# A change to a kernel

A Trainium2 kernel in raw Bass. Each change is traced through the code before it is run; then its result is given, and at the end why.

## The inputs

From the reference program:

~~~python
kernel_name = 'mk_xattn_seq_d1_seqx_r2_56a0f2'
~~~

The reference program's inputs, by name, type and shape:

~~~text
x: float32 [16, 256, 512]
ctx_1024: float32 [16, 256, 512]
L0_xattn_Wk: float32 [512, 512]
L0_xattn_bk: float32 [512]
L0_xattn_Wv: float32 [512, 512]
L0_xattn_bv: float32 [512]
L0_xattn_Wo: float32 [512, 512]
L0_xattn_bo: float32 [512]
L0_xattn_gammas: float32 [16, 1, 1]
L0_xattn_ln1_w: float32 [512]
L0_xattn_ln1_b: float32 [512]
L0_xattn_W1: float32 [2048, 512]
L0_xattn_b1: float32 [2048]
L0_xattn_W2: float32 [512, 2048]
L0_xattn_b2: float32 [512]
L0_xattn_ln2_w: float32 [512]
L0_xattn_ln2_b: float32 [512]
~~~

## The kernel

This version passes the check below. Parts that the changes do not touch are left out, as marked.

~~~python
from contextlib import ExitStack
import concourse.bass as bass
from concourse import mybir
F32 = mybir.dt.float32
F32R = mybir.dt.float32r
I32 = mybir.dt.int32
ALU = mybir.AluOpType
ACT = mybir.ActivationFunctionType
AX_X = mybir.AxisListType.X
P = 128
NEG = -1e32
EPS_LN = 1e-5
R_MAX = 132.54745276195996
R_TINY = 1e-30
def build(nc, x_rows, x_t, ctx_t, wk, bk, wv, bv, wo, bo, gammas, ln1_w, ln1_b,
          w1, b1, w2, b2, ln2_w, ln2_b, out):
    B, S, D = x_rows.shape
    H = gammas.shape[0]
    F = b1.shape[1] * P
    DK = D // H
    KT = D // P
    RT = S // P
    NQ = D // P
    HQ = P // DK
    FT = F // P
    SCALE = 1.0 / float(DK) ** 0.5
    assert RT == 2 and HQ == 4 and NQ == 4
    LATE, EARLY = S, P
    SPAN = LATE + EARLY
    BLK = SPAN + 2
    QW = HQ * BLK
    GR = 512
    GT = GR // P
    NG = B * S // GR
    x1_dram = nc.dram_tensor("x1_rows", (B * S, D), F32, kind="Internal").ap()
    x1_by_batch = x1_dram.rearrange("(b t p) n -> b p t n", b=B, p=P)
    x1_by_group = x1_dram.rearrange("(g t p) n -> g p t n", g=NG, p=P)
    x_by_batch = x_rows.rearrange("b (t p) n -> b p t n", p=P)
    out_by_group = out.rearrange("b s n -> (b s) n").rearrange("(g t p) n -> g p t n", g=NG, p=P)
    with ExitStack() as whole:
        def sem(name):
            return whole.enter_context(nc.semaphore(name))
        def tensor(stack, name, shape, dt=F32):
            return stack.enter_context(nc.sbuf_tensor(name, shape, dt))
        bank = [whole.enter_context(nc.psum_tensor(f"bank{i}", [P, 512], F32)) for i in range(8)]
        ident = tensor(whole, "ident", [P, P])
        half = tensor(whole, "minus_half", [P, GT])
        tiny = tensor(whole, "tiny", [P, 1])
        ph1 = ExitStack()
        wk_hi, wk_lo, wv_hi, wv_lo, wo_hi, wo_lo = (
            tensor(ph1, n, [P, KT, D], F32R) for n in ("wk_hi", "wk_lo", "wv_hi", "wv_lo", "wo_hi", "wo_lo"))
        x_raw = tensor(ph1, "x_raw", [P, KT, S])
        c_raw = tensor(ph1, "c_raw", [P, KT, S])
        x_hi, x_lo, c_hi, c_lo = (tensor(ph1, n, [P, KT, S], F32R) for n in ("x_hi", "x_lo", "c_hi", "c_lo"))
        qk_parts = tensor(ph1, "qk_parts", [P, 2, 4, S], F32R)
        q_alone = tensor(ph1, "q_alone", [P, 2, 2, HQ, S], F32R)
        v_sb = tensor(ph1, "v_sb", [P, 2, RT, D])
        s_sb = tensor(ph1, "s_sb", [P, NQ, HQ, SPAN])
        w_sb = tensor(ph1, "w_sb", [P, NQ, QW])
        p_sb = tensor(ph1, "p_sb", [P, HQ, SPAN])
        pt_sb = tensor(ph1, "pt_sb", [P, 2, HQ, SPAN])
        zi_wide = tensor(ph1, "zi_wide", [P, 2, HQ, DK])
        cc_sb = tensor(ph1, "cc_sb", [P, 2, S])
        cc_hi = tensor(ph1, "cc_hi", [P, NQ, S], F32R)
        cc_lo = tensor(ph1, "cc_lo", [P, NQ, S], F32R)
        xrow = tensor(ph1, "xrow", [P, RT, D])
        u_sb = tensor(ph1, "u_sb", [P, RT, D])
        bv_bc, bo_bc, l1w_bc, l1b_bc = (tensor(ph1, n, [P, D]) for n in ("bv_bc", "bo_bc", "l1w_bc", "l1b_bc"))
        bk_col = tensor(ph1, "bk_col", [P, NQ])
        dist = tensor(ph1, "dist", [P, S])
        mask = tensor(ph1, "mask", [P, S])
        carry = tensor(ph1, "carry", [P, QW])
        g_in = tensor(ph1, "g_in", [P, H])
        gamma2 = tensor(ph1, "gamma2", [P, H, 2])
        m1, nm1, zi, gz, m2, nm2, z2 = (
            tensor(ph1, n, [P, NQ, HQ, 2]) for n in ("m1", "nm1", "zi", "gz", "m2", "nm2", "z2"))
        bn1 = tensor(ph1, "bn1", [P, RT, 6])
        iota_i = cc_sb[:, 0].bitcast(I32)
        g_tmp = cc_sb[:, 1, 0:8 * H].rearrange("p (n h) -> p n h", n=8)
        mv1 = tensor(ph1, "mv1", [P, RT, 2])
        rstd1 = tensor(ph1, "rstd1", [P, RT])
        ph1.close()
        w1_hi, w1_lo = (tensor(whole, n, [P, FT, KT, P], F32R) for n in ("w1_hi", "w1_lo"))
        w2_hi, w2_lo = (tensor(whole, n, [P, FT, D], F32R) for n in ("w2_hi", "w2_lo"))
        w_raw = tensor(whole, "w_raw", [P, 2, 2, 512])
        x1 = tensor(whole, "x1", [P, 2, GT, D])
        xt_hi, xt_lo = (tensor(whole, n, [P, KT, GR], F32R) for n in ("xt_hi", "xt_lo"))
        h_sb = tensor(whole, "h_sb", [P, 2, GR])
        h_hi, h_lo = (tensor(whole, n, [P, 2, GR], F32R) for n in ("h_hi", "h_lo"))
        y_sb = tensor(whole, "y_sb", [P, GT, D])
        b2_bc, l2w_bc, l2b_bc = (tensor(whole, n, [P, D]) for n in ("b2_bc", "l2w_bc", "l2b_bc"))
        b1_col = tensor(whole, "b1_col", [P, FT])
        bn2 = tensor(whole, "bn2", [P, GT, 6])
        mv2 = tensor(whole, "mv2", [P, GT, 2])
        rstd2 = tensor(whole, "rstd2", [P, GT])
        wraw_in = sem("wraw_in")
        cons_in = sem("cons_in")
        const_ok = sem("const_ok")
        w_hi_ok = sem("w_hi_ok")
        w_lo_ok = sem("w_lo_ok")
        gam_act = sem("gam_act")
        gam_dve = sem("gam_dve")
        xraw_in = sem("xraw_in")
# ... lines 104 to 114 left out
        s_mm = sem("s_mm")
# ... lines 116 to 128 left out
        p_ok = sem("p_ok")
# ... lines 130 to 135 left out
        cc_ok = sem("cc_ok")
# ... lines 137 to 139 left out
        u_ok = sem("u_ok")
# ... lines 141 to 147 left out
        x1_out = sem("x1_out")
        ffw_in = [sem(f"ffw_in{n}") for n in range(2)]
        ffw_hi_ok = sem("ffw_hi_ok")
        ffw_lo_ok = sem("ffw_lo_ok")
        ffc_in = sem("ffc_in")
        x1_in = [sem(f"x1_in{n}") for n in range(2)]
        xt_mm = sem("xt_mm")
        xt_hi_ok = sem("xt_hi_ok")
        xt_lo_ok = sem("xt_lo_ok")
        h_mm = sem("h_mm")
        h_ok = sem("h_ok")
# ... lines 159 to 172 left out
        y_bank, h_bank, xt_bank = bank[0:4], bank[4:6], bank[6:8]
# ... lines 174 to 176 left out
        def three_passes(pe, dst, a_hi, a_lo, b_hi, b_lo, start, stop):
            nc.tensor.matmul(dst, a_hi, b_hi, start=start, stop=False)
            nc.tensor.matmul(dst, a_hi, b_lo, start=False, stop=False)
            return nc.tensor.matmul(dst, a_lo, b_hi, start=False, stop=stop)
# ... lines 181 to 190 left out
        def over_groups(engine, group):
            group(0, 0, True, False)
            with engine.Fori(1, NG // 2) as j:
                group(j * 2 - 1, 1, False, False)
                group(j * 2, 0, False, False)
            group(NG - 1, 1, False, True)
        carried = sem("carried")
        def alone(engine):
            engine.sem_inc(carried)
        block = whole.enter_context(nc.Block())
        @block.sync
        def _(sp):
            for n, w in enumerate((wk, wv, wo)):
                sp.dma_start(s_sb_flat(s_sb)[:, n * KT * D:(n + 1) * KT * D],
                             w.rearrange("p k n -> p (k n)")).then_inc(wraw_in, 16)
            sp.dma_start(x_raw[:], x_t[0]).then_inc(xraw_in, 16)
            sp.dma_start(c_raw[:], ctx_t[0]).then_inc(craw_in, 16)
            for dst, src in ((bv_bc, bv), (bo_bc, bo), (l1w_bc, ln1_w), (l1b_bc, ln1_b), (g_in, gammas)):
                sp.dma_start(dst[:], src.partition_broadcast(P)).then_inc(cons_in, 16)
            sp.dma_start(bk_col[:], bk).then_inc(cons_in, 16)
            sp.dma_start(xrow[:], x_by_batch[0]).then_inc(xrow_in, 16)
            def inputs(i):
                sp.wait_ge(xc_lo_ok, 2 * i)
# ... lines 214 to 216 left out
            def queries(i, c):
                sp.wait_ge(qk_lo_ok, NQ * i + c + 1)
                for h in range(HQ):
                    rows = slice(DK * h, DK * h + DK)
                    sp.dma_start(q_alone[rows, c % 2, :, h].bitcast(F32),
                                 qk_parts[rows, c % 2, 0:2].bitcast(F32)).then_inc(q_in[c % 2], 16)
            def rows_of(i):
                sp.wait_ge(u_ok, RT * i)
                alone(sp)
                sp.dma_start(xrow[:], x_by_batch[i]).then_inc(xrow_in, 16)
            def step(i, slot, now, last, older, ahead, load):
                if now:
                    queries(i, 1)
                    queries(i, 2)
                    queries(i, 3)
                if load:
                    inputs(i + 2)
                if older and last:
                    rows_of(i - 1)
                if ahead:
                    queries(i + 1, 0)
                if older:
                    sp.wait_ge(x1_ok, i - 1)
                    alone(sp)
                    sp.dma_start(x1_by_batch[i - 2], u_sb[:]).then_inc(x1_out, 16)
            inputs(1)
            sp.wait_ge(const_ok, CONSTS)
            queries(0, 0)
            over_batches(sp, step)
            sp.wait_ge(x1_out, 16 * B)
            for dst, src in ((b2_bc, b2), (l2w_bc, ln2_w), (l2b_bc, ln2_b)):
                sp.dma_start(dst[:], src.partition_broadcast(P)).then_inc(ffc_in, 16)
            sp.dma_start(b1_col[:], b1).then_inc(ffc_in, 16)
            sp.dma_start(x1[:, 0], x1_by_group[0]).then_inc(x1_in[0], 16)
            for f in range(FT):
                if f >= 2:
                    sp.wait_ge(ffw_hi_ok, 2 * (f - 1))
                    sp.wait_ge(ffw_lo_ok, 2 * (f - 1))
                sp.dma_start(w_raw[:, f % 2, 0], w1[:, f].rearrange("p k m -> p (k m)")).then_inc(ffw_in[f % 2], 16)
                sp.dma_start(w_raw[:, f % 2, 1], w2[:, f]).then_inc(ffw_in[f % 2], 16)
                if f == 4:
                    sp.dma_start(x1[:, 1], x1_by_group[1]).then_inc(x1_in[1], 16)
            def group(g, slot, more):
                sp.wait_ge(out_ok, GT * g + GT)
                alone(sp)
                sp.dma_start(out_by_group[g], y_sb[:]).then_inc(out_st, 16)
                if more:
                    sp.dma_start(x1[:, slot], x1_by_group[g + 2]).then_inc(x1_in[slot], 16)
# ... lines 265 to 271 left out
            sp.wait_ge(out_st, 16 * (NG - 1 + GT))
        @block.tensor
        def _(pe):
            def project_rows(i, t, now):
                if now and t == 0:
                    pe.wait_ge(v_ok, RT * i + 2)
                elif now:
                    pe.wait_ge(qk_lo_ok, NQ * i + 4)
                else:
                    pe.wait_ge(u_ok, RT * (i - 3) + t + 1)
                if t == 0:
                    pe.wait_ge(cc_lo_ok, NQ * (i - 2) + NQ)
                rows = slice(P * t, P * t + P)
                for k in range(KT):
                    mm = three_passes(pe, pj_bank[t][:], cc_hi[:, k, rows], cc_lo[:, k, rows],
                                      wo_hi[:, k], wo_lo[:, k], k == 0, k == KT - 1)
                mm.then_inc(wo_mm, 1)
            def values(i, t):
                pe.wait_ge(qk_lo_ok, NQ * i + 2 + t)
                rows = slice(P * t, P * t + P)
                for k in range(KT):
                    mm = three_passes(pe, pj_bank[1 - t][:], c_hi[:, k, rows], c_lo[:, k, rows],
                                      wv_hi[:, k], wv_lo[:, k], k == 0, k == KT - 1)
                mm.then_inc(v_mm, 1)
# ... lines 296 to 363 left out
            def step(i, slot, now, last, older, ahead, load):
                if now:
                    scores(i, 0, (2, 3))
                if older:
                    attend_quad(i - 2, slot, 3)
                if now:
                    queries_keys(i, 2, older)
                    values(i, 0)
                if last:
# ... lines 373 to 403 left out
                    queries_keys(i + 1, 1, older)
                if ahead:
                    scores(i + 1, 0, (0, 1))
            pe.wait_ge(w_hi_ok, 3)
            pe.wait_ge(w_lo_ok, 3)
            pe.wait_ge(const_ok, CONSTS)
            queries_keys(0, 0, False)
            queries_keys(0, 1, False)
            scores(0, 0, (0, 1))
            over_batches(pe, step)
            def turn_rows(g, slot, ks, first):
                for k in ks:
                    if k == 0:
                        pe.wait_ge(x1_in[slot], group_bytes(g, slot))
                    if first and k < 2:
                        pe.wait_ge(x1_out, 16 * B)
                    else:
                        pe.wait_ge(xt_hi_ok, KT * g + k - 1)
                        pe.wait_ge(xt_lo_ok, KT * g + k - 1)
                    for t in range(GT):
                        mm = nc.tensor.transpose(xt_bank[k % 2][:, P * t:P * t + P],
                                                 x1[:, slot, t, P * k:P * k + P], ident[:])
                    mm.then_inc(xt_mm, 1)
            def hidden(g, f, first):
                if f == 0:
                    pe.wait_ge(xt_hi_ok, KT * g + KT)
                    pe.wait_ge(xt_lo_ok, KT * g + KT)
                if f >= 2 or not first:
                    pe.wait_ge(h_ok, FT * g + f - 1)
                if first:
                    pe.wait_ge(ffw_hi_ok, 2 * f + 2)
                    pe.wait_ge(ffw_lo_ok, 2 * f + 2)
                for k in range(KT):
                    mm = three_passes(pe, h_bank[f % 2][:], w1_hi[:, f, k], w1_lo[:, f, k],
                                      xt_hi[:, k], xt_lo[:, k], k == 0, k == KT - 1)
                mm.then_inc(h_mm, 1)
            def add_hidden(g, f, first):
                pe.wait_ge(h_hi_ok, FT * g + f + 1)
                pe.wait_ge(h_lo_ok, FT * g + f + 1)
                for t in range(GT):
                    if f == 0 and not first:
                        pe.wait_ge(y_ok, GT * (g - 1) + t + 1)
                    rows = slice(P * t, P * t + P)
                    mm = three_passes(pe, y_bank[t][:], h_hi[:, f % 2, rows], h_lo[:, f % 2, rows],
                                      w2_hi[:, f], w2_lo[:, f], f == 0, f == FT - 1)
                mm.then_inc(y_step, 1)
            def group(g, slot, first, last):
                for f in range(FT):
                    hidden(g, f, first)
                    if f == FT - 1 and not last:
                        turn_rows(g + 1, 1 - slot, (0, 1), False)
                    if f >= 1:
                        add_hidden(g, f - 1, first)
                if not last:
                    turn_rows(g + 1, 1 - slot, (2, 3), False)
                add_hidden(g, FT - 1, first)
            turn_rows(0, 0, range(KT), True)
            over_groups(pe, group)
        @block.scalar
        def _(act):
            act.wait_ge(gam_dve, 1)
            nc.scalar.activation(g_tmp[:, 1], g_tmp[:, 0], ACT.Exp).then_inc(gam_act, 1)
            act.wait_ge(const_ok, CONSTS)
            act.wait_ge(cons_in, 16 * 6)
            def qk_high(i, c):
                act.wait_ge(qk_mm, NQ * i + c + 1)
                if c >= 2:
                    act.wait_ge(s_mm, 16 * i + HQ * (c - 1))
                elif not (isinstance(i, int) and i == 0):
                    act.wait_ge(s_mm, 16 * (i - 1) + HQ * (c + 3))
                nc.scalar.activation(qk_parts[:, c % 2, 0:4:2], pj_bank[c % 2][:].rearrange("p (n s) -> p n s", n=2),
                                     ACT.Identity, bias=bk_col[:, c:c + 1]).then_inc(qk_hi_ok, 1)
# ... lines 476 to 544 left out
                        qk_high(i, 2)
                    if last:
                        turned(i - 1, c)
            qk_high(0, 0)
            qk_high(0, 1)
            over_batches(act, step)
            act.wait_ge(x1_out, 16 * B)
            act.wait_ge(ffc_in, 16 * 4)
            def rows_high(g, first):
                for k in range(KT):
                    act.wait_ge(xt_mm, KT * g + k + 1)
                    if k == 0 and not first:
                        act.wait_ge(h_mm, FT * g)
                    nc.scalar.copy(xt_hi[:, k], xt_bank[k % 2][:]).then_inc(xt_hi_ok, 1)
            def group(g, slot, first, last):
                for f in range(FT):
                    act.wait_ge(h_mm, FT * g + f + 1)
# ... lines 562 to 568 left out
                    nc.scalar.copy(h_hi[:, f % 2], h_sb[:, f % 2]).then_inc(h_hi_ok, 1)
                if not last:
                    rows_high(g + 1, False)
            rows_high(0, True)
            over_groups(act, group)
        @block.vector
        def _(dve):
            for n, hi in enumerate((wk_hi, wv_hi, wo_hi)):
                dve.wait_ge(wraw_in, 16 * 3)
                nc.vector.tensor_copy(hi[:].rearrange("p k n -> p (k n)"),
                                      s_sb_flat(s_sb)[:, n * KT * D:(n + 1) * KT * D]).then_inc(w_hi_ok, 1)
            def split_inputs(i, done):
                dve.wait_ge(xraw_in, 16 * i + 16)
                dve.wait_ge(craw_in, 16 * i + 16)
                if done:
                    dve.wait_ge(qk_mm, NQ * i)
                    dve.wait_ge(v_mm, RT * i)
                nc.vector.tensor_copy(x_hi[:], x_raw[:]).then_inc(xc_hi_ok, 1)
                nc.vector.tensor_copy(c_hi[:], c_raw[:]).then_inc(xc_hi_ok, 1)
            split_inputs(0, False)
            dve.wait_ge(cons_in, 16 * 6)
            chain = [0]
            def then(ins):
                chain[0] += 1
                ins.then_inc(gam_dve, 1)
                dve.wait_ge(gam_dve, chain[0])
# ... lines 595 to 607 left out
            for t in range(2):
                then(nc.vector.tensor_tensor(gamma2[:, :, t], sp, sp, ALU.mult))
            dve.wait_ge(const_ok, CONSTS)
            dve.wait_ge(w_lo_ok, 3)
            def qk_low(i, c):
                dve.wait_ge(qk_hi_ok, NQ * i + c + 1)
                src = pj_bank[c % 2][:].rearrange("p (n s) -> p n s", n=2)
                nc.vector.scalar_tensor_tensor(qk_parts[:, c % 2, 1:4:2], src, bk_col[:, c:c + 1],
                                               qk_parts[:, c % 2, 0:4:2].bitcast(F32), ALU.add,
                                               ALU.subtract).then_inc(qk_lo_ok, 1)
            def value_rows(i, slot, t, older):
                if older and t == 0:
                    dve.wait_ge(av_mm, NQ * (i - 2) + NQ)
                dve.wait_ge(v_mm, RT * i + t + 1)
                nc.vector.tensor_tensor(v_sb[:, slot, t], pj_bank[1 - t][:], bv_bc[:], ALU.add).then_inc(v_ok, 1)
# ... lines 623 to 648 left out
            def decay(i, c):
                dve.wait_ge(t_ok, NQ * i + c + 1)
                dve.wait_ge(gz_ok, NQ * i + c + 1)
                for h in range(HQ):
                    for t in range(2):
                        a, z = head_block(c, h, t == 0)
                        r = nc.vector.tensor_scalar(w_sb[:, c, a:z], w_sb[:, c, a:z], gz[:, c, h, t:t + 1],
                                                    R_MAX, ALU.mult, ALU.min)
                r.then_inc(r_ok, 1)
# ... lines 658 to 695 left out
            def normalise(i):
                dve.wait_ge(rstd1_ok, i + 1)
                for t in range(RT):
                    nc.vector.tensor_scalar(u_sb[:, t], u_sb[:, t], mv1[:, t, 0:1], rstd1[:, t:t + 1],
                                            ALU.subtract, ALU.mult).then_inc(norm1_ok, 1)
            def step(i, slot, now, last, older, ahead, load):
                if now:
                    mask_scores(i, 0, (0, 1))
                if older:
                    concat(i - 2, 2)
# ... lines 706 to 712 left out
                    qk_low(i, 2)
                if older:
                    concat(i - 2, 3)
                if now:
                    value_rows(i, slot, 0, older)
                if last:
                    decay(i - 1, 3)
                    totals(i - 1, 0)
                if now:
                    mask_scores(i, 1, range(HQ))
                    value_rows(i, slot, 1, older)
                    running_sums(i, 0)
                    qk_low(i, 3)
# ... lines 726 to 762 left out
                    decay(i, 2)
                if older:
                    normalise(i - 2)
                if now:
                    decayed_scores(i, 0)
            qk_low(0, 0)
            over_batches(dve, step)
            dve.wait_ge(x1_out, 16 * B)
            dve.wait_ge(ffc_in, 16 * 4)
            def weights_high(f):
                dve.wait_ge(ffw_in[f % 2], 32 * (f // 2 + 1))
                nc.vector.tensor_copy(w1_hi[:, f].rearrange("p k m -> p (k m)"), w_raw[:, f % 2, 0]).then_inc(ffw_hi_ok, 1)
                nc.vector.tensor_copy(w2_hi[:, f], w_raw[:, f % 2, 1]).then_inc(ffw_hi_ok, 1)
            def rows_low(g):
                for k in range(KT):
                    dve.wait_ge(xt_hi_ok, KT * g + k + 1)
                    nc.vector.tensor_tensor(xt_lo[:, k], xt_bank[k % 2][:], xt_hi[:, k].bitcast(F32),
                                            ALU.subtract).then_inc(xt_lo_ok, 1)
            def group_moments(g):
                for t in range(GT):
                    dve.wait_ge(y_ok, GT * g + t + 1)
                    nc.vector.bn_stats(bn2[:, t], y_sb[:, t]).then_inc(bn2_ok, 1)
                for t in range(GT):
                    dve.wait_ge(bn2_ok, GT * g + t + 1)
                    alone(dve)
                    nc.vector.bn_aggr(mv2[:, t], bn2[:, t]).then_inc(mv2_ok, 1)
# ... lines 789 to 792 left out
                                            ALU.subtract, ALU.mult).then_inc(norm2_ok, 1)
            def group(g, slot, first, last):
                for f in range(FT):
                    if first and f + 2 < FT:
                        weights_high(f + 2)
                    dve.wait_ge(h_hi_ok, FT * g + f + 1)
                    nc.vector.tensor_tensor(h_lo[:, f % 2], h_sb[:, f % 2], h_hi[:, f % 2].bitcast(F32),
                                            ALU.subtract).then_inc(h_lo_ok, 1)
# ... lines 801 to 812 left out
                if last:
                    group_moments(g)
                    group_normalise(g)
            weights_high(0)
            weights_high(1)
            rows_low(0)
            over_groups(dve, group)
        @block.gpsimd
        def _(pool):
# ... lines 822 to 833 left out
                                    pattern=[[-1, P]], channel_multiplier=1).then_inc(const_ok, 1)
            nc.gpsimd.memset(carry[:].rearrange("p (h w) -> p h w", h=HQ)[:, :, 0:LATE + 2:LATE + 1],
                             0.0).then_inc(const_ok, 1)
            for n, (hi, lo) in enumerate(((wk_hi, wk_lo), (wv_hi, wv_lo), (wo_hi, wo_lo))):
                pool.wait_ge(w_hi_ok, n + 1)
                nc.gpsimd.tensor_tensor(lo[:].rearrange("p k n -> p (k n)"),
                                        s_sb_flat(s_sb)[:, n * KT * D:(n + 1) * KT * D],
                                        hi[:].rearrange("p k n -> p (k n)").bitcast(F32),
                                        ALU.subtract).then_inc(w_lo_ok, 1)
            def split_inputs(i):
                for n, (raw, hi, lo) in enumerate(((x_raw, x_hi, x_lo), (c_raw, c_hi, c_lo))):
                    pool.wait_ge(xc_hi_ok, 2 * i + n + 1)
                    nc.gpsimd.tensor_tensor(lo[:], raw[:], hi[:].bitcast(F32), ALU.subtract).then_inc(xc_lo_ok, 1)
            split_inputs(0)
            pool.wait_ge(const_ok, CONSTS)
            pool.wait_ge(cons_in, 16 * 6)
            def add_bias(i):
                pool.wait_ge(xrow_in, 16 * i + 16)
                nc.gpsimd.tensor_tensor(xrow[:], xrow[:], bo_bc[:].unsqueeze(1).broadcast_to([P, RT, D]),
                                        ALU.add).then_inc(xb_ok, 1)
# ... lines 854 to 883 left out
            def step(i, slot, now, last, older, ahead, load):
# ... lines 885 to 887 left out
                    split_concat(i - 2, 2)
                    split_concat(i - 2, 3)
                    add_bias(i - 2)
                if now:
                    times_distance(i, 0)
                if last:
                    split_concat(i - 1, 0)
# ... lines 895 to 903 left out
                    deviation(i - 2)
                    scale_shift(i - 2)
            over_batches(pool, step)
            pool.wait_ge(x1_out, 16 * B)
            pool.wait_ge(ffc_in, 16 * 4)
            def weights_low(f):
                pool.wait_ge(ffw_hi_ok, 2 * f + 2)
                nc.gpsimd.tensor_tensor(w1_lo[:, f].rearrange("p k m -> p (k m)"), w_raw[:, f % 2, 0],
                                        w1_hi[:, f].rearrange("p k m -> p (k m)").bitcast(F32),
                                        ALU.subtract).then_inc(ffw_lo_ok, 1)
                nc.gpsimd.tensor_tensor(w2_lo[:, f], w_raw[:, f % 2, 1], w2_hi[:, f].bitcast(F32),
                                        ALU.subtract).then_inc(ffw_lo_ok, 1)
            def group_norm(g):
                pool.wait_ge(mv2_ok, GT * g + GT)
                alone(pool)
# ... lines 919 to 925 left out
                    nc.gpsimd.tensor_tensor(y_sb[:, t], y_sb[:, t], l2b_bc[:], ALU.add).then_inc(out_ok, 1)
            def group(g, slot, first, last):
                if first:
                    for f in range(2, FT):
                        weights_low(f)
                else:
                    group_norm(g - 1)
                pool.wait_ge(xt_mm, KT * g + KT)
                nc.gpsimd.tensor_tensor(x1[:, slot], x1[:, slot], b2_bc[:].unsqueeze(1).broadcast_to([P, GT, D]),
                                        ALU.add).then_inc(xb2_ok, 1)
                if last:
                    group_norm(g)
            weights_low(0)
            weights_low(1)
            over_groups(pool, group)
CONSTS = 11
def s_sb_flat(s_sb):
    return s_sb[:].rearrange("p c h w -> p (c h w)")
def group_bytes(g, slot):
    return 16 * (g // 2 + 1) if isinstance(g, int) else 8 * (g - slot) + 16
def kernel(**inputs):
# ... lines 947 to 951 left out
    B, S, D = x.shape
    F = a["b1"].shape[0]
# ... lines 954 to 968 left out
    aps = [nc.dram_tensor(k, v.shape, mybir.dt.from_np(v.dtype), kind="ExternalInput").ap()
           for k, v in arrays.items()]
    out = nc.dram_tensor("out", (B, S, D), F32, kind="ExternalOutput").ap()
# ... lines 972 to 975 left out
~~~

## The check

Each version is built for the chip and then run in the instruction-level simulator with its race detector on. The run must end, and the outputs must be finite and agree with the reference within bounds. A version can fail by a data race, a semaphore race, a deadlock, NaN or inf, wrong values, a read of memory that it has not written, or a refusal by the build. The simulator fills memory that was never written with NaN and refuses most reads of bytes that still belong to an earlier tile.

## Change 1, to the kernel above

~~~diff
--- before.py
+++ after.py
@@ -47,16 +47,20 @@
         half = tensor(whole, "minus_half", [P, GT])
         tiny = tensor(whole, "tiny", [P, 1])
         ph1 = ExitStack()
-        wk_hi, wk_lo, wv_hi, wv_lo, wo_hi, wo_lo = (
-            tensor(ph1, n, [P, KT, D], F32R) for n in ("wk_hi", "wk_lo", "wv_hi", "wv_lo", "wo_hi", "wo_lo"))
+        wk_hi, wk_lo, wv_hi, wv_lo = (tensor(ph1, n, [P, KT, D], F32R) for n in ("wk_hi", "wk_lo", "wv_hi", "wv_lo"))
         x_raw = tensor(ph1, "x_raw", [P, KT, S])
         c_raw = tensor(ph1, "c_raw", [P, KT, S])
         x_hi, x_lo, c_hi, c_lo = (tensor(ph1, n, [P, KT, S], F32R) for n in ("x_hi", "x_lo", "c_hi", "c_lo"))
         qk_parts = tensor(ph1, "qk_parts", [P, 2, 4, S], F32R)
         q_alone = tensor(ph1, "q_alone", [P, 2, 2, HQ, S], F32R)
-        v_sb = tensor(ph1, "v_sb", [P, 2, RT, D])
+        mask = tensor(ph1, "mask", [P, S])
+        dist = tensor(ph1, "dist", [P, S])
+        carry = tensor(ph1, "carry", [P, QW])
+        bv_bc = tensor(ph1, "bv_bc", [P, D])
         s_sb = tensor(ph1, "s_sb", [P, NQ, HQ, SPAN])
         w_sb = tensor(ph1, "w_sb", [P, NQ, QW])
+        wo_hi, wo_lo = (tensor(ph1, n, [P, KT, D], F32R) for n in ("wo_hi", "wo_lo"))
+        v_sb = tensor(ph1, "v_sb", [P, 2, RT, D])
         p_sb = tensor(ph1, "p_sb", [P, HQ, SPAN])
         pt_sb = tensor(ph1, "pt_sb", [P, 2, HQ, SPAN])
         zi_wide = tensor(ph1, "zi_wide", [P, 2, HQ, DK])
@@ -65,38 +69,37 @@
         cc_lo = tensor(ph1, "cc_lo", [P, NQ, S], F32R)
         xrow = tensor(ph1, "xrow", [P, RT, D])
         u_sb = tensor(ph1, "u_sb", [P, RT, D])
-        bv_bc, bo_bc, l1w_bc, l1b_bc = (tensor(ph1, n, [P, D]) for n in ("bv_bc", "bo_bc", "l1w_bc", "l1b_bc"))
+        bo_bc, l1w_bc, l1b_bc = (tensor(ph1, n, [P, D]) for n in ("bo_bc", "l1w_bc", "l1b_bc"))
         bk_col = tensor(ph1, "bk_col", [P, NQ])
-        dist = tensor(ph1, "dist", [P, S])
-        mask = tensor(ph1, "mask", [P, S])
-        carry = tensor(ph1, "carry", [P, QW])
         g_in = tensor(ph1, "g_in", [P, H])
         gamma2 = tensor(ph1, "gamma2", [P, H, 2])
         m1, nm1, zi, gz, m2, nm2, z2 = (
             tensor(ph1, n, [P, NQ, HQ, 2]) for n in ("m1", "nm1", "zi", "gz", "m2", "nm2", "z2"))
         bn1 = tensor(ph1, "bn1", [P, RT, 6])
+        mv1 = tensor(ph1, "mv1", [P, RT, 2])
+        rstd1 = tensor(ph1, "rstd1", [P, RT])
         iota_i = cc_sb[:, 0].bitcast(I32)
         g_tmp = cc_sb[:, 1, 0:8 * H].rearrange("p (n h) -> p n h", n=8)
-        mv1 = tensor(ph1, "mv1", [P, RT, 2])
-        rstd1 = tensor(ph1, "rstd1", [P, RT])
         ph1.close()
-        w1_hi, w1_lo = (tensor(whole, n, [P, FT, KT, P], F32R) for n in ("w1_hi", "w1_lo"))
-        w2_hi, w2_lo = (tensor(whole, n, [P, FT, D], F32R) for n in ("w2_hi", "w2_lo"))
         w_raw = tensor(whole, "w_raw", [P, 2, 2, 512])
         x1 = tensor(whole, "x1", [P, 2, GT, D])
         xt_hi, xt_lo = (tensor(whole, n, [P, KT, GR], F32R) for n in ("xt_hi", "xt_lo"))
         h_sb = tensor(whole, "h_sb", [P, 2, GR])
         h_hi, h_lo = (tensor(whole, n, [P, 2, GR], F32R) for n in ("h_hi", "h_lo"))
-        y_sb = tensor(whole, "y_sb", [P, GT, D])
         b2_bc, l2w_bc, l2b_bc = (tensor(whole, n, [P, D]) for n in ("b2_bc", "l2w_bc", "l2b_bc"))
         b1_col = tensor(whole, "b1_col", [P, FT])
         bn2 = tensor(whole, "bn2", [P, GT, 6])
         mv2 = tensor(whole, "mv2", [P, GT, 2])
         rstd2 = tensor(whole, "rstd2", [P, GT])
-        wraw_in = sem("wraw_in")
+        ffw = tensor(whole, "ffw", [P, FT, 4, 512], F32R)
+        y_sb = tensor(whole, "y_sb", [P, GT, D])
+        EARLY_TILES = 8
+        wraw_in = [sem(f"{n}_raw_in") for n in ("wk", "wv", "wo")]
+        col_in = sem("col_in")
         cons_in = sem("cons_in")
         const_ok = sem("const_ok")
         w_hi_ok = sem("w_hi_ok")
+        wk_lo_ok = sem("wk_lo_ok")
         w_lo_ok = sem("w_lo_ok")
         gam_act = sem("gam_act")
         gam_dve = sem("gam_dve")
@@ -200,14 +203,19 @@
         block = whole.enter_context(nc.Block())
         @block.sync
         def _(sp):
-            for n, w in enumerate((wk, wv, wo)):
+            def raw_weight(n, w):
                 sp.dma_start(s_sb_flat(s_sb)[:, n * KT * D:(n + 1) * KT * D],
-                             w.rearrange("p k n -> p (k n)")).then_inc(wraw_in, 16)
+                             w.rearrange("p k n -> p (k n)")).then_inc(wraw_in[n], 16)
+            raw_weight(0, wk)
             sp.dma_start(x_raw[:], x_t[0]).then_inc(xraw_in, 16)
             sp.dma_start(c_raw[:], ctx_t[0]).then_inc(craw_in, 16)
-            for dst, src in ((bv_bc, bv), (bo_bc, bo), (l1w_bc, ln1_w), (l1b_bc, ln1_b), (g_in, gammas)):
+            sp.dma_start(bk_col[:], bk).then_inc(col_in, 16)
+            sp.dma_start(g_in[:], gammas.partition_broadcast(P)).then_inc(col_in, 16)
+            raw_weight(1, wv)
+            sp.dma_start(bv_bc[:], bv.partition_broadcast(P)).then_inc(cons_in, 16)
+            raw_weight(2, wo)
+            for dst, src in ((bo_bc, bo), (l1w_bc, ln1_w), (l1b_bc, ln1_b)):
                 sp.dma_start(dst[:], src.partition_broadcast(P)).then_inc(cons_in, 16)
-            sp.dma_start(bk_col[:], bk).then_inc(cons_in, 16)
             sp.dma_start(xrow[:], x_by_batch[0]).then_inc(xrow_in, 16)
             def inputs(i):
                 sp.wait_ge(xc_lo_ok, 2 * i)
@@ -220,11 +228,22 @@
                     rows = slice(DK * h, DK * h + DK)
                     sp.dma_start(q_alone[rows, c % 2, :, h].bitcast(F32),
                                  qk_parts[rows, c % 2, 0:2].bitcast(F32)).then_inc(q_in[c % 2], 16)
+            def hidden_weights(f):
+                if f >= 2:
+                    sp.wait_ge(ffw_lo_ok, f - 1)
+                sp.dma_start(w_raw[:, f % 2, 0], w1[:, f].rearrange("p k m -> p (k m)")).then_inc(ffw_in[f % 2], 16)
+                sp.dma_start(w_raw[:, f % 2, 1], w2[:, f]).then_inc(ffw_in[f % 2], 16)
             def rows_of(i):
                 sp.wait_ge(u_ok, RT * i)
                 alone(sp)
                 sp.dma_start(xrow[:], x_by_batch[i]).then_inc(xrow_in, 16)
             def step(i, slot, now, last, older, ahead, load):
+                if last and not now:
+                    sp.wait_ge(s_mm, 16 * B)
+                    hidden_weights(0)
+                    hidden_weights(1)
+                    sp.dma_start(x1[:, 0], x1_by_group[0]).then_inc(x1_in[0], 16)
+                    sp.dma_start(b1_col[:], b1).then_inc(ffc_in, 16)
                 if now:
                     queries(i, 1)
                     queries(i, 2)
@@ -235,6 +254,9 @@
                     rows_of(i - 1)
                 if ahead:
                     queries(i + 1, 0)
+                if not last and not now:
+                    hidden_weights(2)
+                    hidden_weights(3)
                 if older:
                     sp.wait_ge(x1_ok, i - 1)
                     alone(sp)
@@ -243,19 +265,13 @@
             sp.wait_ge(const_ok, CONSTS)
             queries(0, 0)
             over_batches(sp, step)
-            sp.wait_ge(x1_out, 16 * B)
             for dst, src in ((b2_bc, b2), (l2w_bc, ln2_w), (l2b_bc, ln2_b)):
                 sp.dma_start(dst[:], src.partition_broadcast(P)).then_inc(ffc_in, 16)
-            sp.dma_start(b1_col[:], b1).then_inc(ffc_in, 16)
-            sp.dma_start(x1[:, 0], x1_by_group[0]).then_inc(x1_in[0], 16)
-            for f in range(FT):
-                if f >= 2:
-                    sp.wait_ge(ffw_hi_ok, 2 * (f - 1))
-                    sp.wait_ge(ffw_lo_ok, 2 * (f - 1))
-                sp.dma_start(w_raw[:, f % 2, 0], w1[:, f].rearrange("p k m -> p (k m)")).then_inc(ffw_in[f % 2], 16)
-                sp.dma_start(w_raw[:, f % 2, 1], w2[:, f]).then_inc(ffw_in[f % 2], 16)
+            for f in range(4, FT):
+                hidden_weights(f)
                 if f == 4:
                     sp.dma_start(x1[:, 1], x1_by_group[1]).then_inc(x1_in[1], 16)
+            sp.wait_ge(x1_out, 16 * B)
             def group(g, slot, more):
                 sp.wait_ge(out_ok, GT * g + GT)
                 alone(sp)
@@ -272,6 +288,31 @@
             sp.wait_ge(out_st, 16 * (NG - 1 + GT))
         @block.tensor
         def _(pe):
+            def turn_rows(g, slot, ks, first):
+                for k in ks:
+                    if k == 0:
+                        pe.wait_ge(x1_in[slot], group_bytes(g, slot))
+                    if first and k < 2:
+                        pe.wait_ge(u_ok, RT * (B - 2) + RT)
+                    else:
+                        pe.wait_ge(xt_hi_ok, KT * g + k - 1)
+                        pe.wait_ge(xt_lo_ok, KT * g + k - 1)
+                    for t in range(GT):
+                        mm = nc.tensor.transpose(xt_bank[k % 2][:, P * t:P * t + P],
+                                                 x1[:, slot, t, P * k:P * k + P], ident[:])
+                    mm.then_inc(xt_mm, 1)
+            def hidden(g, f, first):
+                if f == 0:
+                    pe.wait_ge(xt_hi_ok, KT * g + KT)
+                    pe.wait_ge(xt_lo_ok, KT * g + KT)
+                if f >= 2 or not first:
+                    pe.wait_ge(h_ok, FT * g + f - 1)
+                if first:
+                    pe.wait_ge(ffw_lo_ok, f + 1)
+                for k in range(KT):
+                    mm = three_passes(pe, h_bank[f % 2][:], ffw[:, f, 0, P * k:P * k + P], ffw[:, f, 1, P * k:P * k + P],
+                                      xt_hi[:, k], xt_lo[:, k], k == 0, k == KT - 1)
+                mm.then_inc(h_mm, 1)
             def project_rows(i, t, now):
                 if now and t == 0:
                     pe.wait_ge(v_ok, RT * i + 2)
@@ -279,7 +320,11 @@
                     pe.wait_ge(qk_lo_ok, NQ * i + 4)
                 else:
                     pe.wait_ge(u_ok, RT * (i - 3) + t + 1)
+                    if i == B + 1 and t == 0:
+                        pe.wait_ge(xt_hi_ok, KT)
+                        pe.wait_ge(xt_lo_ok, KT)
                 if t == 0:
+                    pe.wait_ge(w_lo_ok, 2)
                     pe.wait_ge(cc_lo_ok, NQ * (i - 2) + NQ)
                 rows = slice(P * t, P * t + P)
                 for k in range(KT):
@@ -288,6 +333,8 @@
                 mm.then_inc(wo_mm, 1)
             def values(i, t):
                 pe.wait_ge(qk_lo_ok, NQ * i + 2 + t)
+                if isinstance(i, int) and i == 0:
+                    pe.wait_ge(w_lo_ok, 1)
                 rows = slice(P * t, P * t + P)
                 for k in range(KT):
                     mm = three_passes(pe, pj_bank[1 - t][:], c_hi[:, k, rows], c_lo[:, k, rows],
@@ -366,6 +413,9 @@
                     scores(i, 0, (2, 3))
                 if older:
                     attend_quad(i - 2, slot, 3)
+                if not last and not now:
+                    pe.wait_ge(cc_ok, NQ * B)
+                    hidden(0, 0, True)
                 if now:
                     queries_keys(i, 2, older)
                     values(i, 0)
@@ -404,39 +454,14 @@
                     queries_keys(i + 1, 1, older)
                 if ahead:
                     scores(i + 1, 0, (0, 1))
-            pe.wait_ge(w_hi_ok, 3)
-            pe.wait_ge(w_lo_ok, 3)
+                if last and not now:
+                    turn_rows(0, 0, range(KT), True)
+            pe.wait_ge(wk_lo_ok, 1)
             pe.wait_ge(const_ok, CONSTS)
             queries_keys(0, 0, False)
             queries_keys(0, 1, False)
             scores(0, 0, (0, 1))
             over_batches(pe, step)
-            def turn_rows(g, slot, ks, first):
-                for k in ks:
-                    if k == 0:
-                        pe.wait_ge(x1_in[slot], group_bytes(g, slot))
-                    if first and k < 2:
-                        pe.wait_ge(x1_out, 16 * B)
-                    else:
-                        pe.wait_ge(xt_hi_ok, KT * g + k - 1)
-                        pe.wait_ge(xt_lo_ok, KT * g + k - 1)
-                    for t in range(GT):
-                        mm = nc.tensor.transpose(xt_bank[k % 2][:, P * t:P * t + P],
-                                                 x1[:, slot, t, P * k:P * k + P], ident[:])
-                    mm.then_inc(xt_mm, 1)
-            def hidden(g, f, first):
-                if f == 0:
-                    pe.wait_ge(xt_hi_ok, KT * g + KT)
-                    pe.wait_ge(xt_lo_ok, KT * g + KT)
-                if f >= 2 or not first:
-                    pe.wait_ge(h_ok, FT * g + f - 1)
-                if first:
-                    pe.wait_ge(ffw_hi_ok, 2 * f + 2)
-                    pe.wait_ge(ffw_lo_ok, 2 * f + 2)
-                for k in range(KT):
-                    mm = three_passes(pe, h_bank[f % 2][:], w1_hi[:, f, k], w1_lo[:, f, k],
-                                      xt_hi[:, k], xt_lo[:, k], k == 0, k == KT - 1)
-                mm.then_inc(h_mm, 1)
             def add_hidden(g, f, first):
                 pe.wait_ge(h_hi_ok, FT * g + f + 1)
                 pe.wait_ge(h_lo_ok, FT * g + f + 1)
@@ -445,11 +470,12 @@
                         pe.wait_ge(y_ok, GT * (g - 1) + t + 1)
                     rows = slice(P * t, P * t + P)
                     mm = three_passes(pe, y_bank[t][:], h_hi[:, f % 2, rows], h_lo[:, f % 2, rows],
-                                      w2_hi[:, f], w2_lo[:, f], f == 0, f == FT - 1)
+                                      ffw[:, f, 2], ffw[:, f, 3], f == 0, f == FT - 1)
                 mm.then_inc(y_step, 1)
             def group(g, slot, first, last):
                 for f in range(FT):
-                    hidden(g, f, first)
+                    if not (first and f == 0):
+                        hidden(g, f, first)
                     if f == FT - 1 and not last:
                         turn_rows(g + 1, 1 - slot, (0, 1), False)
                     if f >= 1:
@@ -457,14 +483,19 @@
                 if not last:
                     turn_rows(g + 1, 1 - slot, (2, 3), False)
                 add_hidden(g, FT - 1, first)
-            turn_rows(0, 0, range(KT), True)
             over_groups(pe, group)
         @block.scalar
         def _(act):
             act.wait_ge(gam_dve, 1)
             nc.scalar.activation(g_tmp[:, 1], g_tmp[:, 0], ACT.Exp).then_inc(gam_act, 1)
             act.wait_ge(const_ok, CONSTS)
-            act.wait_ge(cons_in, 16 * 6)
+            act.wait_ge(col_in, 32)
+            def rows_high(g, first):
+                for k in range(KT):
+                    act.wait_ge(xt_mm, KT * g + k + 1)
+                    if k == 0 and not first:
+                        act.wait_ge(h_mm, FT * g)
+                    nc.scalar.copy(xt_hi[:, k], xt_bank[k % 2][:]).then_inc(xt_hi_ok, 1)
             def qk_high(i, c):
                 act.wait_ge(qk_mm, NQ * i + c + 1)
                 if c >= 2:
@@ -545,17 +576,12 @@
                         qk_high(i, 2)
                     if last:
                         turned(i - 1, c)
+                if last and not now:
+                    rows_high(0, True)
             qk_high(0, 0)
             qk_high(0, 1)
             over_batches(act, step)
-            act.wait_ge(x1_out, 16 * B)
             act.wait_ge(ffc_in, 16 * 4)
-            def rows_high(g, first):
-                for k in range(KT):
-                    act.wait_ge(xt_mm, KT * g + k + 1)
-                    if k == 0 and not first:
-                        act.wait_ge(h_mm, FT * g)
-                    nc.scalar.copy(xt_hi[:, k], xt_bank[k % 2][:]).then_inc(xt_hi_ok, 1)
             def group(g, slot, first, last):
                 for f in range(FT):
                     act.wait_ge(h_mm, FT * g + f + 1)
@@ -569,14 +595,18 @@
                     nc.scalar.copy(h_hi[:, f % 2], h_sb[:, f % 2]).then_inc(h_hi_ok, 1)
                 if not last:
                     rows_high(g + 1, False)
-            rows_high(0, True)
             over_groups(act, group)
         @block.vector
         def _(dve):
-            for n, hi in enumerate((wk_hi, wv_hi, wo_hi)):
-                dve.wait_ge(wraw_in, 16 * 3)
+            def weight_high(n, hi):
+                dve.wait_ge(wraw_in[n], 16)
                 nc.vector.tensor_copy(hi[:].rearrange("p k n -> p (k n)"),
                                       s_sb_flat(s_sb)[:, n * KT * D:(n + 1) * KT * D]).then_inc(w_hi_ok, 1)
+            weight_high(0, wk_hi)
+            dve.wait_ge(w_hi_ok, 1)
+            nc.vector.tensor_tensor(wk_lo[:].rearrange("p k n -> p (k n)"), s_sb_flat(s_sb)[:, 0:KT * D],
+                                    wk_hi[:].rearrange("p k n -> p (k n)").bitcast(F32),
+                                    ALU.subtract).then_inc(wk_lo_ok, 1)
             def split_inputs(i, done):
                 dve.wait_ge(xraw_in, 16 * i + 16)
                 dve.wait_ge(craw_in, 16 * i + 16)
@@ -586,7 +616,9 @@
                 nc.vector.tensor_copy(x_hi[:], x_raw[:]).then_inc(xc_hi_ok, 1)
                 nc.vector.tensor_copy(c_hi[:], c_raw[:]).then_inc(xc_hi_ok, 1)
             split_inputs(0, False)
-            dve.wait_ge(cons_in, 16 * 6)
+            weight_high(1, wv_hi)
+            weight_high(2, wo_hi)
+            dve.wait_ge(col_in, 32)
             chain = [0]
             def then(ins):
                 chain[0] += 1
@@ -608,7 +640,15 @@
             for t in range(2):
                 then(nc.vector.tensor_tensor(gamma2[:, :, t], sp, sp, ALU.mult))
             dve.wait_ge(const_ok, CONSTS)
-            dve.wait_ge(w_lo_ok, 3)
+            dve.wait_ge(wk_lo_ok, 1)
+            def weights_high(f):
+                dve.wait_ge(ffw_in[f % 2], 32 * (f // 2 + 1))
+                nc.vector.tensor_copy(ffw[:, f, 0:4:2], w_raw[:, f % 2]).then_inc(ffw_hi_ok, 1)
+            def rows_low(g):
+                for k in range(KT):
+                    dve.wait_ge(xt_hi_ok, KT * g + k + 1)
+                    nc.vector.tensor_tensor(xt_lo[:, k], xt_bank[k % 2][:], xt_hi[:, k].bitcast(F32),
+                                            ALU.subtract).then_inc(xt_lo_ok, 1)
             def qk_low(i, c):
                 dve.wait_ge(qk_hi_ok, NQ * i + c + 1)
                 src = pj_bank[c % 2][:].rearrange("p (n s) -> p n s", n=2)
@@ -616,6 +656,8 @@
                                                qk_parts[:, c % 2, 0:4:2].bitcast(F32), ALU.add,
                                                ALU.subtract).then_inc(qk_lo_ok, 1)
             def value_rows(i, slot, t, older):
+                if isinstance(i, int) and i == 0:
+                    dve.wait_ge(cons_in, 16 * 4)
                 if older and t == 0:
                     dve.wait_ge(av_mm, NQ * (i - 2) + NQ)
                 dve.wait_ge(v_mm, RT * i + t + 1)
@@ -699,6 +741,9 @@
                     nc.vector.tensor_scalar(u_sb[:, t], u_sb[:, t], mv1[:, t, 0:1], rstd1[:, t:t + 1],
                                             ALU.subtract, ALU.mult).then_inc(norm1_ok, 1)
             def step(i, slot, now, last, older, ahead, load):
+                if last and not now:
+                    weights_high(0)
+                    weights_high(1)
                 if now:
                     mask_scores(i, 0, (0, 1))
                 if older:
@@ -713,12 +758,18 @@
                     qk_low(i, 2)
                 if older:
                     concat(i - 2, 3)
+                if not last and not now:
+                    dve.wait_ge(p_ok, 16 * B)
+                    weights_high(2)
+                    weights_high(3)
                 if now:
                     value_rows(i, slot, 0, older)
                 if last:
                     decay(i - 1, 3)
                     totals(i - 1, 0)
                 if now:
+                    if not last:
+                        dve.wait_ge(w_lo_ok, 2)
                     mask_scores(i, 1, range(HQ))
                     value_rows(i, slot, 1, older)
                     running_sums(i, 0)
@@ -763,21 +814,12 @@
                     decay(i, 2)
                 if older:
                     normalise(i - 2)
+                if last and not now:
+                    rows_low(0)
                 if now:
                     decayed_scores(i, 0)
             qk_low(0, 0)
             over_batches(dve, step)
-            dve.wait_ge(x1_out, 16 * B)
-            dve.wait_ge(ffc_in, 16 * 4)
-            def weights_high(f):
-                dve.wait_ge(ffw_in[f % 2], 32 * (f // 2 + 1))
-                nc.vector.tensor_copy(w1_hi[:, f].rearrange("p k m -> p (k m)"), w_raw[:, f % 2, 0]).then_inc(ffw_hi_ok, 1)
-                nc.vector.tensor_copy(w2_hi[:, f], w_raw[:, f % 2, 1]).then_inc(ffw_hi_ok, 1)
-            def rows_low(g):
-                for k in range(KT):
-                    dve.wait_ge(xt_hi_ok, KT * g + k + 1)
-                    nc.vector.tensor_tensor(xt_lo[:, k], xt_bank[k % 2][:], xt_hi[:, k].bitcast(F32),
-                                            ALU.subtract).then_inc(xt_lo_ok, 1)
             def group_moments(g):
                 for t in range(GT):
                     dve.wait_ge(y_ok, GT * g + t + 1)
@@ -793,8 +835,10 @@
                                             ALU.subtract, ALU.mult).then_inc(norm2_ok, 1)
             def group(g, slot, first, last):
                 for f in range(FT):
-                    if first and f + 2 < FT:
-                        weights_high(f + 2)
+                    if first and f + 4 < FT:
+                        if f + 4 == EARLY_TILES:
+                            dve.wait_ge(x1_out, 16 * B)
+                        weights_high(f + 4)
                     dve.wait_ge(h_hi_ok, FT * g + f + 1)
                     nc.vector.tensor_tensor(h_lo[:, f % 2], h_sb[:, f % 2], h_hi[:, f % 2].bitcast(F32),
                                             ALU.subtract).then_inc(h_lo_ok, 1)
@@ -813,9 +857,6 @@
                 if last:
                     group_moments(g)
                     group_normalise(g)
-            weights_high(0)
-            weights_high(1)
-            rows_low(0)
             over_groups(dve, group)
         @block.gpsimd
         def _(pool):
@@ -834,19 +875,23 @@
                                     pattern=[[-1, P]], channel_multiplier=1).then_inc(const_ok, 1)
             nc.gpsimd.memset(carry[:].rearrange("p (h w) -> p h w", h=HQ)[:, :, 0:LATE + 2:LATE + 1],
                              0.0).then_inc(const_ok, 1)
-            for n, (hi, lo) in enumerate(((wk_hi, wk_lo), (wv_hi, wv_lo), (wo_hi, wo_lo))):
-                pool.wait_ge(w_hi_ok, n + 1)
-                nc.gpsimd.tensor_tensor(lo[:].rearrange("p k n -> p (k n)"),
-                                        s_sb_flat(s_sb)[:, n * KT * D:(n + 1) * KT * D],
-                                        hi[:].rearrange("p k n -> p (k n)").bitcast(F32),
-                                        ALU.subtract).then_inc(w_lo_ok, 1)
             def split_inputs(i):
                 for n, (raw, hi, lo) in enumerate(((x_raw, x_hi, x_lo), (c_raw, c_hi, c_lo))):
                     pool.wait_ge(xc_hi_ok, 2 * i + n + 1)
                     nc.gpsimd.tensor_tensor(lo[:], raw[:], hi[:].bitcast(F32), ALU.subtract).then_inc(xc_lo_ok, 1)
             split_inputs(0)
+            for n, (hi, lo) in enumerate(((wv_hi, wv_lo), (wo_hi, wo_lo))):
+                pool.wait_ge(w_hi_ok, n + 2)
+                nc.gpsimd.tensor_tensor(lo[:].rearrange("p k n -> p (k n)"),
+                                        s_sb_flat(s_sb)[:, (n + 1) * KT * D:(n + 2) * KT * D],
+                                        hi[:].rearrange("p k n -> p (k n)").bitcast(F32),
+                                        ALU.subtract).then_inc(w_lo_ok, 1)
             pool.wait_ge(const_ok, CONSTS)
-            pool.wait_ge(cons_in, 16 * 6)
+            pool.wait_ge(cons_in, 16 * 4)
+            def weights_low(f):
+                pool.wait_ge(ffw_hi_ok, f + 1)
+                nc.gpsimd.tensor_tensor(ffw[:, f, 1:4:2], w_raw[:, f % 2], ffw[:, f, 0:4:2].bitcast(F32),
+                                        ALU.subtract).then_inc(ffw_lo_ok, 1)
             def add_bias(i):
                 pool.wait_ge(xrow_in, 16 * i + 16)
                 nc.gpsimd.tensor_tensor(xrow[:], xrow[:], bo_bc[:].unsqueeze(1).broadcast_to([P, RT, D]),
@@ -888,6 +933,12 @@
                     split_concat(i - 2, 2)
                     split_concat(i - 2, 3)
                     add_bias(i - 2)
+                if last and not now:
+                    weights_low(0)
+                    weights_low(1)
+                if not last and not now:
+                    weights_low(2)
+                    weights_low(3)
                 if now:
                     times_distance(i, 0)
                 if last:
@@ -904,15 +955,7 @@
                     deviation(i - 2)
                     scale_shift(i - 2)
             over_batches(pool, step)
-            pool.wait_ge(x1_out, 16 * B)
             pool.wait_ge(ffc_in, 16 * 4)
-            def weights_low(f):
-                pool.wait_ge(ffw_hi_ok, 2 * f + 2)
-                nc.gpsimd.tensor_tensor(w1_lo[:, f].rearrange("p k m -> p (k m)"), w_raw[:, f % 2, 0],
-                                        w1_hi[:, f].rearrange("p k m -> p (k m)").bitcast(F32),
-                                        ALU.subtract).then_inc(ffw_lo_ok, 1)
-                nc.gpsimd.tensor_tensor(w2_lo[:, f], w_raw[:, f % 2, 1], w2_hi[:, f].bitcast(F32),
-                                        ALU.subtract).then_inc(ffw_lo_ok, 1)
             def group_norm(g):
                 pool.wait_ge(mv2_ok, GT * g + GT)
                 alone(pool)
@@ -926,7 +969,7 @@
                     nc.gpsimd.tensor_tensor(y_sb[:, t], y_sb[:, t], l2b_bc[:], ALU.add).then_inc(out_ok, 1)
             def group(g, slot, first, last):
                 if first:
-                    for f in range(2, FT):
+                    for f in range(4, FT):
                         weights_low(f)
                 else:
                     group_norm(g - 1)
@@ -935,8 +978,6 @@
                                         ALU.add).then_inc(xb2_ok, 1)
                 if last:
                     group_norm(g)
-            weights_low(0)
-            weights_low(1)
             over_groups(pool, group)
 CONSTS = 11
 def s_sb_flat(s_sb):
~~~

### Trace

1. Hunks in order, without judgement.
- SBUF order: `mask`, `dist`, `carry`, `bv_bc` move ahead of `s_sb`; `wo_hi/lo` and `v_sb` follow `w_sb`. In phase two, `ffw [P, FT, 4, 512]` replaces `w1_*`/`w2_*`, near the end before `y_sb`.
- Semaphores: `wraw_in` becomes three; `col_in` and `wk_lo_ok` are new.
- sync: load order; `hidden_weights`, x1 group 0 and `b1_col` issue at step B, tiles 2 and 3 at B+1; the `x1_out` wait moves down.
- tensor: `turn_rows(0)` at the end of step B, `hidden(0,0)` in step B+1, new `xt_*`, `w_lo_ok` and `cc_ok` waits.
- scalar, vector, gpsimd: `rows_high(0)`, `rows_low(0)`, early weight tiles; several `x1_out`/`ffc_in` waits removed; wk_lo moves to vector.

2. Overlay in bytes from the end of `tiny`, with D=512, S=256, QW=1544. Phase one: wk_hi 0, wk_lo 8192, wv_hi 16384, wv_lo 24576, x_raw 32768, c_raw 36864, x_hi..c_lo 40960–57344, qk_parts to 65536, q_alone to 81920, mask to 82944, dist to 83968, carry to 90144, bv_bc to 92192, s_sb to 116768, w_sb to 141472, wo to 157856. Phase two: w_raw 0–8192, x1 to 24576, xt_hi to 32768, xt_lo to 40960, h_* to 53248, three rows to 59392, then b1_col, bn2, mv2, rstd2; ffw starts near 59.6 KB, 8192 per tile. The phase-one set is unchanged, so its total does not grow.

3. Tile map. Tile 0 lies on qk_parts/q_alone, tile 1 on q_alone, tile 2 on q_alone/mask/dist/carry, tile 3 on carry/bv_bc and about 200 bytes of s_sb. Tiles 4–6 lie on s_sb/w_sb, tiles 7 and 8 on w_sb; tile 9 is the first to reach wo_hi. The line `if f + 4 == EARLY_TILES: dve.wait_ge(x1_out, 16 * B)` guards tile 8 onward, so wo and v_sb are safe if FT exceeds 8. FT is 2048 / 128 = 16 by the input shapes; the constant itself supposes more than eight tiles.

4. Are tiles 0 and 1 early? Sync does `sp.wait_ge(s_mm, 16 * B)` before their loads, and vector waits `ffw_in`. All scores are then complete, hence all queries, keys, and q_alone and qk_parts reads. The same wait covers w_raw over wk_hi, x1 slot 0 over wk_lo, and b1_col over qk_parts.

5. Can that wait hang? `qk_high(i+1,1)` needs `s_mm` 16(i+1) while step i still runs (`queries_keys(i + 1, 1, older)`). So scores of batch i need only work from step i or before, and vector blocking at the top of step B does not stop them.

6. x1 group 0 reads DRAM rows of batches 0 and 1 with no printed `x1_out` wait. Is the read ordered? In step B-1 sync waited `x1_ok` B-2, so u_sb had been rewritten for batch B-3. u_sb is one buffer whose store is recorded only by `x1_out`; the wait on that reuse must lie in left-out lines (`residual` is partly hidden). Under it, batches up to B-4 have landed. `Fori(1, NG // 2)` with NG = B/2 implies B of 8 or more, so batches 0 and 1 are stored. For group 1, `x1_ok` B at step B+1 covers batches 2 and 3 likewise.

7. Tiles 2 and 3 wait `dve.wait_ge(p_ok, 16 * B)`. Distance products, running sums, decay and decayed scores precede the last p. The body that raises `p_ok` is left out, but batch B-1 is `turned(i - 1, c)` at step B, which needs p, so the wait can be met at B+1. s_sb and w_sb have served their use by then, which covers tiles 4–7.

8. w_raw slots: `hidden_weights(2)` waits `ffw_lo_ok` 1, f=3 waits 2, f=15 would wait 14. Low follows high (`pool.wait_ge(ffw_hi_ok, f + 1)`), so both readers have finished. Each tile has one high and one low instruction, matching f+1. Two DMAs give 32 per tile, matching `32 * (f // 2 + 1)`.

9. Layout: high fills indices 0 and 2 with shape [P,2,512], low fills 1 and 3; hidden reads `ffw[:, f, 0]` and 1 in 128-column pieces and add_hidden reads 2 and 3. GpSimd has only SBUF operands, as the Trainium skill's PSUM page requires.

10. PSUM. The phase-one bank map is left out. `turn_rows` waits `u_ok` 2(B-1), meaning projection of B-2 is consumed; `project_rows` at B+1 waits `xt_hi_ok` and `xt_lo_ok` KT before writing again. Could `turn_rows(1)` overwrite the last projection before its reader? It comes after `hidden(0, FT-1)`, which waits `ffw_lo_ok` FT; vector reached those tiles only past `x1_out` 16*B, so the reader is done. `hidden(0,0)` follows `cc_ok` NQ*B; the skill's PE page says matmuls complete in program order, so earlier writes have finished too.

11. Step B/B+1 cycle check. `turn_rows(0)` at k=2 needs `rows_low`, after `normalise(B-2)`; that depends on projections issued earlier in PE step B. `hidden(0,0)` needs `weights_low(0)` from pool step B. Pool's `weights_low(2)` needs vector past `concat(B-1,3)`, whose PE source precedes `hidden`. No cycle appears.

12. Start-up. Raw wk, wv, wo occupy s_sb 0–8192, 8192–16384, 16384–24576. Quad 0 of s_sb ends at 6144, covered by `wk_lo_ok`; quad 1 crosses 8192 and follows `dve.wait_ge(w_lo_ok, 2)` at i=0. `values` waits `w_lo_ok` 1 and `project_rows` 2. `col_in` gets two DMAs (32) and `cons_in` four (64); bv_bc is read after `cons_in, 16 * 4`. Pool waits `w_hi_ok` 2 then 3, and vector raises them in that order.

13. Removed waits. Scalar and pool keep `ffc_in` 64 before b1_col and b2_bc. y_sb lies over cc_hi's tail, cc_lo and xrow; vector's `x1_out` at f=4 of group 0 precedes the last f, when y can be complete. bn2 and mv2 lie on dead qk_parts.

14. No fault is found on the printed lines. The riskiest new access is the DRAM read of x1 group 0 at step B, closed by the `x1_ok` chain of step 6; next are tiles 2–7, closed by the `p_ok` wait. The forecast is that this version passes, with doubt left for the hidden bank map and residual body.

Verdict before the run: it passes the check (chance of passing: 80 in 100).

### Result

The version passed the check.

## Why change 1 passed

A near version deadlocked:

~~~text
DeadlockException: Deadlock detected!
simulate(): machine quiescent with 9 timeline(s) still parked — deadlock:
  Core 0: SP waits for PL, PL waits for DVE, DVE waits for SP.
  The program has branches, so an instruction said to be still to come may never run.
  Core 0: SP is stuck at I-312 (EventSemaphore, just before kernel.py:260): x1_ok (Sem156) is 15 and must be >= 16. PL I-9303 (TensorTensor, kernel.py:926) would add 1, but comes 6 instructions after I-9292, where PL is stuck.
[cut]
~~~

From that version to this one:

~~~diff
--- before.py
+++ after.py
@@ -255,4 +255,7 @@
                 if ahead:
                     queries(i + 1, 0)
+                if not last and not now:
+                    hidden_weights(2)
+                    hidden_weights(3)
                 if older:
                     sp.wait_ge(x1_ok, i - 1)
@@ -263,6 +266,4 @@
             queries(0, 0)
             over_batches(sp, step)
-            hidden_weights(2)
-            hidden_weights(3)
             for dst, src in ((b2_bc, b2), (l2w_bc, ln2_w), (l2b_bc, ln2_b)):
                 sp.dma_start(dst[:], src.partition_broadcast(P)).then_inc(ffc_in, 16)
~~~

The place that the near version breaks is the sync queue at step B+1. It must issue tiles 2 and 3 before `sp.wait_ge(x1_ok, i - 1)`, which there asks for B, and the message's 16 puts B at 16. `hidden_weights(2)` and `hidden_weights(3)` stand above that wait, and their own waits, `ffw_lo_ok` 1 and 2, are met by `weights_low(0)` and `weights_low(1)` from step B.

The near version issued both after `over_batches(sp, step)`. At B+1 vector runs `weights_high(2)`, which waits `ffw_in[0]` for 64 and sees 32. Pool's `weights_low(2)` waits `ffw_hi_ok` for 3, and with vector held it stays at 2. Pool's add that would bring `x1_ok` to 16 comes after it. Sync waits for that add with the two loads still behind it.

The message prints this as SP on PL, PL on DVE, DVE on SP, with `x1_ok` at 15 and I-9303 six instructions beyond I-9292. It does not print the waits of DVE or of I-9292, so `ffw_in` and `ffw_hi_ok` are likely.

The rule comes from code and message: each engine's stream runs in order, so a load must precede a wait that depends on it.

The trace in hindsight. The forecast was right. Steps 5, 8 and 11 carried the progress argument. Step 5 closed the `s_mm` wait and step 8 counted `ffw_lo_ok` 1 and 2 correctly. Step 11 checked tensor, vector and pool at B+1, but left out sync's order of `hidden_weights(2)` against the `x1_ok` wait, the link that the near version breaks.

Step 6 rests on the partly hidden `residual`, step 7 on the hidden raising of `p_ok`, and step 10 on a bank map it calls left out. Step 13's place for `y_sb` needs FT = 16, which the printed input shapes give. The pass settles these doubts for the simulator only; a chip run was not run.

To carry over. When weight loads move into a pipeline's last steps, place each load in its issuing queue against that queue's next wait, and follow whether the increment awaited comes from an engine that first needs the load.
